# First hand-synchronised version of the fused two-layer GroupNorm and attention kernel, with split-precision matmuls and a batch-pipelined schedule over all five engines

A Trainium2 kernel in raw Bass, reviewed for correctness before it was run.

## The reference

~~~python
import numpy as np
import jax
import jax.numpy as jnp
def _softmax(x, axis=-1):
    return jax.nn.softmax(x, axis=axis)
def _gelu(x):
    return jax.nn.gelu(x, approximate=True)
def _silu(x):
    return jax.nn.silu(x)
def _sigmoid(x):
    return jax.nn.sigmoid(x)
def _layernorm(x, axis=-1, eps=1e-05):
    m = jnp.mean(x, axis=axis, keepdims=True)
    v = jnp.var(x, axis=axis, keepdims=True)
    return (x - m) / jnp.sqrt(v + eps)
def _scatter_add(tgt, idx, src, axis=0):
    return tgt.at[idx].add(src)
def _segment_sum(src, seg, n):
    return jax.ops.segment_sum(src, seg, n)
kernel_name = 'mk_conv_seq_d2_conv_nhwc256_r4_544317'
def setup_inputs(seed: int=0):
    np.random.seed(seed)
    _w = jnp.asarray
    def _rec_inputs():
        import jax
        import jax.numpy as jnp
        _gk = jax.random.key(seed)
        x = -0.0002928 + 1 * jax.random.normal(jax.random.fold_in(_gk, 1), (4, 16, 16, 64), jnp.float32)
        return x
    x = _rec_inputs()
    def _L0_conv_setup():
        import jax, jax.numpy as jnp
        import numpy as np
        N_GROUPS = 8
        N_HEADS = 4
        EPS = 1e-05
        def _group_norm(x, scale, bias):
            B, H, W, C = x.shape
            g = N_GROUPS
            xg = x.reshape(B, H, W, g, C // g)
            mean = xg.mean(axis=(1, 2, 4), keepdims=True)
            var = xg.var(axis=(1, 2, 4), keepdims=True)
            xn = ((xg - mean) * jax.lax.rsqrt(var + EPS)).reshape(B, H, W, C)
            return xn * scale + bias
        key = jax.random.key(seed)
        ks = jax.random.split(key, 4)
        B, H, W, C = (4, 16, 16, 64)
        x = jax.random.normal(ks[0], (B, H, W, C), dtype=jnp.float32)
        gn_scale = jnp.ones((C,), dtype=jnp.float32)
        gn_bias = jnp.zeros((C,), dtype=jnp.float32)
        w_qkv = jax.random.normal(ks[1], (C, 3 * C), dtype=jnp.float32) * C ** (-0.5)
        w_out = jax.random.normal(ks[2], (C, C), dtype=jnp.float32) * C ** (-0.5)
        b_out = jnp.zeros((C,), dtype=jnp.float32)
        return {'x': x, 'gn_scale': gn_scale, 'gn_bias': gn_bias, 'w_qkv': w_qkv, 'w_out': w_out, 'b_out': b_out}
    _L0_conv_all = _L0_conv_setup()
    _L0_conv_in = {k: v for k, v in _L0_conv_all.items() if k in ('gn_scale', 'gn_bias', 'w_qkv', 'w_out', 'b_out')}
    del _L0_conv_all
    def _L1_conv_setup():
        import jax, jax.numpy as jnp
        import numpy as np
        UNITS = 64
        GROUPS = 8
        EPS = 0.001
        def group_norm(x, gamma, beta, groups=GROUPS, eps=EPS):
            B, H, W, C = x.shape
            xg = x.reshape(B, H, W, groups, C // groups)
            mean = xg.mean(axis=(1, 2, 4), keepdims=True)
            var = xg.var(axis=(1, 2, 4), keepdims=True)
            xn = (xg - mean) * jax.lax.rsqrt(var + eps)
            xn = xn.reshape(B, H, W, C)
            return xn * gamma + beta
        key = jax.random.key(seed)
        ks = jax.random.split(key, 10)
        B, H, W, C = (4, 16, 16, UNITS)
        s = 1.0 / np.sqrt(C)
        x = jax.random.normal(ks[0], (B, H, W, C), dtype=jnp.float32)
        return {'x': x, 'gamma': jnp.ones((C,), jnp.float32), 'beta': jnp.zeros((C,), jnp.float32), 'Wq': jax.random.uniform(ks[1], (C, C), jnp.float32, -s, s), 'bq': jnp.zeros((C,), jnp.float32), 'Wk': jax.random.uniform(ks[2], (C, C), jnp.float32, -s, s), 'bk': jnp.zeros((C,), jnp.float32), 'Wv': jax.random.uniform(ks[3], (C, C), jnp.float32, -s, s), 'bv': jnp.zeros((C,), jnp.float32), 'Wp': jax.random.uniform(ks[4], (C, C), jnp.float32, -1e-05, 1e-05), 'bp': jnp.zeros((C,), jnp.float32)}
    _L1_conv_all = _L1_conv_setup()
    _L1_conv_in = {k: v for k, v in _L1_conv_all.items() if k in ('gamma', 'beta', 'Wq', 'bq', 'Wk', 'bk', 'Wv', 'bv', 'Wp', 'bp')}
    del _L1_conv_all
    return {'x': x, 'L0_conv_gn_scale': _L0_conv_in['gn_scale'], 'L0_conv_gn_bias': _L0_conv_in['gn_bias'], 'L0_conv_w_qkv': _L0_conv_in['w_qkv'], 'L0_conv_w_out': _L0_conv_in['w_out'], 'L0_conv_b_out': _L0_conv_in['b_out'], 'L1_conv_gamma': _L1_conv_in['gamma'], 'L1_conv_beta': _L1_conv_in['beta'], 'L1_conv_Wq': _L1_conv_in['Wq'], 'L1_conv_bq': _L1_conv_in['bq'], 'L1_conv_Wk': _L1_conv_in['Wk'], 'L1_conv_bk': _L1_conv_in['bk'], 'L1_conv_Wv': _L1_conv_in['Wv'], 'L1_conv_bv': _L1_conv_in['bv'], 'L1_conv_Wp': _L1_conv_in['Wp'], 'L1_conv_bp': _L1_conv_in['bp']}
def reference(x, L0_conv_gn_scale, L0_conv_gn_bias, L0_conv_w_qkv, L0_conv_w_out, L0_conv_b_out, L1_conv_gamma, L1_conv_beta, L1_conv_Wq, L1_conv_bq, L1_conv_Wk, L1_conv_bk, L1_conv_Wv, L1_conv_bv, L1_conv_Wp, L1_conv_bp):
    import jax
    import jax.numpy as jnp
    def _L0_conv_ref(x, gn_scale, gn_bias, w_qkv, w_out, b_out):
        import jax, jax.numpy as jnp
        import numpy as np
        N_GROUPS = 8
        N_HEADS = 4
        EPS = 1e-05
        def _group_norm(x, scale, bias):
            B, H, W, C = x.shape
            g = N_GROUPS
            xg = x.reshape(B, H, W, g, C // g)
            mean = xg.mean(axis=(1, 2, 4), keepdims=True)
            var = xg.var(axis=(1, 2, 4), keepdims=True)
            xn = ((xg - mean) * jax.lax.rsqrt(var + EPS)).reshape(B, H, W, C)
            return xn * scale + bias
        B, H, W, C = x.shape
        hd = C // N_HEADS
        scale = C ** (-0.5)
        xn = _group_norm(x, gn_scale, gn_bias)
        qkv = jnp.einsum('bhwc,cd->bhwd', xn, w_qkv)
        qkv = qkv.reshape(B, H * W, N_HEADS, 3 * hd)
        q, k, v = jnp.split(qkv, 3, axis=-1)
        atten = jnp.einsum('bihd,bjhd->bijh', q, k) * scale
        atten = jax.nn.softmax(atten, axis=2)
        res = jnp.einsum('bijh,bjhd->bihd', atten, v)
        res = res.reshape(B, H, W, C)
        res = jnp.einsum('bhwc,cd->bhwd', res, w_out) + b_out
        return res + xn
    def _L1_conv_ref(x, gamma, beta, Wq, bq, Wk, bk, Wv, bv, Wp, bp):
        import jax, jax.numpy as jnp
        import numpy as np
        UNITS = 64
        GROUPS = 8
        EPS = 0.001
        def group_norm(x, gamma, beta, groups=GROUPS, eps=EPS):
            B, H, W, C = x.shape
            xg = x.reshape(B, H, W, groups, C // groups)
            mean = xg.mean(axis=(1, 2, 4), keepdims=True)
            var = xg.var(axis=(1, 2, 4), keepdims=True)
            xn = (xg - mean) * jax.lax.rsqrt(var + eps)
            xn = xn.reshape(B, H, W, C)
            return xn * gamma + beta
        B, H, W, C = x.shape
        scale = jnp.float32(C) ** (-0.5)
        xn = group_norm(x, gamma, beta)
        n = H * W
        xf = xn.reshape(B, n, C)
        q = xf @ Wq + bq
        k = xf @ Wk + bk
        v = xf @ Wv + bv
        attn = jnp.einsum('bnc,bmc->bnm', q, k) * scale
        attn = jax.nn.softmax(attn, axis=-1)
        out = jnp.einsum('bnm,bmc->bnc', attn, v)
        out = out @ Wp + bp
        return xn + out.reshape(B, H, W, C)
    def _gn(v, G=32, eps=1e-05):
        B_, H_, W_, C_ = v.shape
        g = v.reshape(B_, H_, W_, G, C_ // G)
        m = jnp.mean(g, axis=(1, 2, 4), keepdims=True)
        s = jnp.var(g, axis=(1, 2, 4), keepdims=True)
        return ((g - m) / jnp.sqrt(s + eps)).reshape(v.shape)
    def _ln_c(v, eps=1e-06):
        m = jnp.mean(v, axis=-1, keepdims=True)
        s = jnp.var(v, axis=-1, keepdims=True)
        return (v - m) / jnp.sqrt(s + eps)
    def _ln_t(v, eps=1e-05):
        m = jnp.mean(v, axis=-1, keepdims=True)
        s = jnp.var(v, axis=-1, keepdims=True)
        return (v - m) / jnp.sqrt(s + eps)
    def _to_tokens(v):
        B_, H_, W_, C_ = v.shape
        return v.reshape(B_, H_ * W_, C_)
    def _from_tokens(t, like):
        return t.reshape(like.shape)
    x = _L0_conv_ref(x, L0_conv_gn_scale, L0_conv_gn_bias, L0_conv_w_qkv, L0_conv_w_out, L0_conv_b_out)
    x = _L1_conv_ref(x, L1_conv_gamma, L1_conv_beta, L1_conv_Wq, L1_conv_bq, L1_conv_Wk, L1_conv_bk, L1_conv_Wv, L1_conv_bv, L1_conv_Wp, L1_conv_bp)
    return x
_drawn_inputs = setup_inputs
def setup_inputs(seed=0):
    import zlib
    import numpy as np
    out = dict(_drawn_inputs(seed))
    spreads = {'L0_conv_gn_scale': (1.0, 0.2),
     'L0_conv_gn_bias': (0.0, 0.1),
     'L0_conv_b_out': (0.0, 0.1),
     'L1_conv_gamma': (1.0, 0.2),
     'L1_conv_beta': (0.0, 0.1),
     'L1_conv_bq': (0.0, 2.0),
     'L1_conv_bk': (0.0, 0.8),
     'L1_conv_bv': (0.0, 2.0),
     'L1_conv_bp': (0.0, 0.1)}
    factors = {'L1_conv_Wq': 64.0, 'L1_conv_Wk': 64.0, 'L1_conv_Wv': 64.0, 'L1_conv_Wp': 64.0}
    for name, (base, spread) in spreads.items():
        noise = np.random.default_rng([zlib.crc32(name.encode()), seed]).standard_normal(out[name].shape)
        drawn = base * np.exp(spread * noise) if base else spread * noise
        out[name] = jnp.asarray(drawn.astype(out[name].dtype))
    for name, factor in factors.items():
        out[name] = (out[name] * factor).astype(out[name].dtype)
    return out
~~~

## The kernel

A first version; none has passed the check yet.

The kernel runs both GroupNorm-plus-attention layers for four images without leaving the chip, in raw engine programs with explicit semaphores. The q, k and v projections and the scores use float32r matmuls on hi/lo splits of weights and activations, so near-fp32 accuracy is kept at the faster rate; probabilities times values stay in fp32. Scores are formed twice, once with queries on partitions for the row maximum and once transposed with the negated maximum added by a matmul, so that exp can write the operand of the value product directly. A seven-round software pipeline overlaps projection, maxima, softmax and the second layer across images, using a four-bank PSUM ring and four dedicated banks.

~~~python
from contextlib import ExitStack
import numpy as np
import concourse.bass as bass
from concourse import mybir
F32 = mybir.dt.float32
F32R = mybir.dt.float32r
ALU = mybir.AluOpType
ACT = mybir.ActivationFunctionType
AX_X = mybir.AxisListType.X
B, N, C = 4, 256, 64
HALF = 128
HEADS = 4
HD = C // HEADS
PAIRS = HEADS // 2
GROUPS = 8
SCALE = float(C) ** -0.5
EPS0, EPS1 = 1e-5, 1e-3
HW = 32
RING = 4
_cols = {}
_width = [0]
def _place(name, width):
    _cols[name] = (_width[0], _width[0] + width)
    _width[0] += width
for _n, _w in (("ident", 128), ("group", C), ("vec", 16)):
    _place(_n, _w)
END_A = _width[0]
for _n, _w in (("qk", 4 * 128), ("v0", C), ("out0", C)):
    _place(_n, _w)
END_B = _width[0]
for _n, _w in (("q1", 128), ("k1", 128), ("eye2", C), ("sel", 2 * 128), ("ones", 128),
               ("v1t", 128), ("p1", C), ("bp", C)):
    _place(_n, _w)
WIDTH = _width[0]
(V_SCALE0, V_BIAS0, V_BOUT, V_SCALE1, V_BIAS1, V_BQ, V_BK, V_BV, V_QMASK, V_KMASK) = range(10)
def tokens(dram):
    return dram.rearrange("b h w c -> b (h w) c").rearrange("b (p t) c -> p b (t c)", t=2)
def build(nc, x, params, out):
    with ExitStack() as ctx:
        def sb(name, shape, dt=F32):
            return ctx.enter_context(nc.sbuf_tensor(name, shape, dt))
        def sem(name):
            return ctx.enter_context(nc.semaphore(name))
        par = sb("par", [128, WIDTH])
        def P(name):
            a, z = _cols[name]
            return par[:, a:z]
        def V(i, rows=C):
            a = _cols["vec"][0] + i
            return par[0:rows, a:a + 1]
        xin = sb("xin", [128, B, HALF])
        wqk_h, wqk_l = sb("wqk_h", [128, 4, 128], F32R), sb("wqk_l", [128, 4, 128], F32R)
        wv0_h, wv0_l = sb("wv0_h", [128, C], F32R), sb("wv0_l", [128, C], F32R)
        wq1_h, wq1_l = sb("wq1_h", [128, 128], F32R), sb("wq1_l", [128, 128], F32R)
        wk1_h, wk1_l = sb("wk1_h", [128, 128], F32R), sb("wk1_l", [128, 128], F32R)
        wvn_h = sb("wvn_h", [128, 2, C], F32R)
        wvp_l = sb("wvp_l", [128, C], F32R)
        sel = sb("sel", [128, PAIRS, 128], F32R)
        ones = sb("ones", [128, 128], F32R)
        row = sb("row", [1, C])
        ones_row = sb("ones_row", [1, 128])
        half = sb("half", [C, B])
        bn = sb("bn", [C, B, 6])
        mv = sb("mv", [C, B, 2])
        dev = sb("dev", [C, B])
        spread = sb("spread", [C, B])
        nmean = sb("nmean", [C, B])
        var = sb("var", [C, B])
        rstd = sb("rstd", [C, B])
        sc = sb("sc", [C, B])
        tb = sb("tb", [C, B])
        bn1, mv1 = sb("bn1", [C, 6]), sb("mv1", [C, 2])
        small1 = sb("small1", [C, 8])
        xn0 = sb("xn0", [C, B, N])
        xs0 = sb("xs0", [128, B, N], F32R)
        qs = sb("qs", [128, 2, PAIRS, N], F32R)
        ks = sb("ks", [128, 2, PAIRS, N], F32R)
        v0 = sb("v0", [128, B, 2, HEADS, HW])
        nmax = sb("nmax", [128, HEADS, 2])
        mcol = sb("mcol", [128, 2, 128], F32R)
        mrow = sb("mrow", [128, 2, N], F32R)
        pt = sb("pt", [128, 2, HEADS, 2, N])
        ot = sb("ot", [128, N])
        rden = sb("rden", [128, 8])
        rn = sb("rn", [128, 8, 32])
        rt = sb("rt", [128, N])
        y1 = sb("y1", [C, N])
        xn1 = sb("xn1", [C, N])
        xs1 = sb("xs1", [128, N], F32R)
        qs1 = sb("qs1", [128, N], F32R)
        kh1, kl1 = sb("kh1", [128, N], F32R), sb("kl1", [128, N], F32R)
        vn = sb("vn", [128, 2, 2, C + 1])
        nmax1 = sb("nmax1", [128, 2])
        mcol1 = sb("mcol1", [128, 2, 2], F32R)
        mrow1 = sb("mrow1", [2, N], F32R)
        pt1 = sb("pt1", [128, 2, N])
        rden1 = sb("rden1", [128, 2])
        res = sb("res", [128, B, 2, C])
        ring = [ctx.enter_context(nc.psum_tensor(f"ring{i}", [128, 2, N], F32)) for i in range(RING)]
        bank_q = ctx.enter_context(nc.psum_tensor("bank_q", [128, 512], F32))
        bank_k = ctx.enter_context(nc.psum_tensor("bank_k", [128, 512], F32))
        bank_m = ctx.enter_context(nc.psum_tensor("bank_m", [128, 512], F32))
        bank_o = ctx.enter_context(nc.psum_tensor("bank_o", [128, 512], F32))
        x_in = [sem(f"x_in{i}") for i in range(2)]
        a_in, b_in, c_in = sem("a_in"), sem("b_in"), sem("c_in")
        out_sent = sem("out_sent")
        xt_ready = sem("xt_ready")
        hop_ready = sem("hop_ready")
        spread_ready = sem("spread_ready")
        rstd_ready = sem("rstd_ready")
        xn_ready = sem("xn_ready")
        xhi_ready = sem("xhi_ready")
        xs_ready = sem("xs_ready")
        w0_hi, w0_lo = sem("w0_hi"), sem("w0_lo")
        w1_hi, w1_lo = sem("w1_hi"), sem("w1_lo")
        const_ready = sem("const_ready")
        q_made, k_made, v_made = sem("q_made"), sem("k_made"), sem("v_made")
        q_hi, k_hi = sem("q_hi"), sem("k_hi")
        q_ready, k_ready, v_ready = sem("q_ready"), sem("k_ready"), sem("v_ready")
        s_made = sem("s_made")
        s_max = sem("s_max")
        mcol_ready, mrow_made = sem("mcol_ready"), sem("mrow_made")
        t_made = sem("t_made")
        exp_done = sem("exp_done")
        pv_made = sem("pv_made")
        rt_ready = sem("rt_ready")
        y_made = sem("y_made")
        o_read = sem("o_read")
        m_read = sem("m_read")
        xn1_ready, xhi1_ready, xs1_ready = sem("xn1_ready"), sem("xhi1_ready"), sem("xs1_ready")
        q1_made, k1_made = sem("q1_made"), sem("k1_made")
        q1_hi, k1_hi, vn_ready = sem("q1_hi"), sem("k1_hi"), sem("vn_ready")
        q1_ready, k1_ready = sem("q1_ready"), sem("k1_ready")
        s1_made, s1_max = sem("s1_made"), sem("s1_max")
        mcol1_ready, mrow1_made = sem("mcol1_ready"), sem("mrow1_made")
        t1_made, exp1_done, pv1_made = sem("t1_made"), sem("exp1_done"), sem("pv1_made")
        wvp_made, wvp_hi, wvp_ready = sem("wvp_made"), sem("wvp_hi"), sem("wvp_ready")
        dve_step = sem("dve_step")
        ROUNDS = range(-2, B + 1)
        ring_order = [("X", b) for b in range(B)]
        q_order, k_order, m_order, o_order = [("WV", 0)], [], [("H0", 0), ("H0", 1)], []
        for r in ROUNDS:
            b, n, m, l = r, r + 1, r + 2, r - 1
            for h in range(HEADS):
                ring_order += [("S", n, h)] * (0 <= n < B) + [("T", b, h)] * (0 <= b < B)
            ring_order += [("S1", l), ("T1", l)] * (0 <= l < B)
            q_order += [("QV1", l)] * (0 <= l < B) + [("Q", m), ("V", m)] * (m < B)
            k_order += [("K1", l)] * (0 <= l < B) + [("K", m)] * (m < B)
            m_order += ([("H1", l, 0), ("H1", l, 1)] * (0 <= l < B) + [("MR", n)] * (0 <= n < B)
                        + [("MR1", l)] * (0 <= l < B))
            o_order += [("PV", b), ("Y", b)] * (0 <= b < B) + [("PV1", l)] * (0 <= l < B)
        read_by = {"X": xn_ready, "S": s_max, "T": exp_done, "S1": s1_max, "T1": exp1_done,
                   "WV": wvp_ready, "Q": q_ready, "V": v_ready, "QV1": q1_ready, "K": k_ready, "K1": k1_ready}
        def m_reads(*key):
            return m_order.index(key) + 1
        def o_reads(*key):
            return o_order.index(key) + 1
        def bank(*key):
            return ring[ring_order.index(key) % RING]
        def wait_bank(pe, order, *key):
            i = order.index(key) - (RING if order is ring_order else 1)
            if i < 0:
                return
            if order is m_order:
                pe.wait_ge(m_read, i + 1)
            elif order is o_order:
                pe.wait_ge(o_read, i + 1)
            else:
                kind, b, *h = order[i]
                pe.wait_ge(read_by[kind], b * HEADS + h[0] + 1 if h else b + 1)
        block = ctx.enter_context(nc.Block())
        @block.sync
        def _(sp):
            for i in range(2):
                sp.dma_start(xin[:, 2 * i:2 * i + 2, :], tokens(x)[:, 2 * i:2 * i + 2, :]).then_inc(x_in[i], 16)
            sp.dma_start(par[:, END_B:WIDTH], params[:, END_B:WIDTH]).then_inc(c_in, 16)
            for b in range(B):
                sp.wait_ge(o_read, o_reads("PV1", b))
                sp.dma_start(tokens(out)[:, b, :], res[:, b, :, :].rearrange("p t c -> p (t c)")).then_inc(out_sent, 16)
            sp.wait_ge(out_sent, 16 * B)
        @block.gpsimd
        def _(pool):
            nc.gpsimd.memset(half[:], -0.5).then_inc(const_ready, 1)
            nc.gpsimd.memset(rn[:], 0.0).then_inc(const_ready, 1)
            nc.gpsimd.memset(mcol[:].bitcast(F32), 0.0).then_inc(const_ready, 1)
            nc.gpsimd.memset(v0[:], 1.0).then_inc(const_ready, 1)
            nc.gpsimd.memset(vn[:], 1.0).then_inc(const_ready, 1)
            nc.gpsimd.memset(ones_row[:], 1.0).then_inc(const_ready, 1)
            pool.wait_ge(const_ready, 1)
            pool.wait_ge(m_read, m_reads("H0", 1))
            nc.gpsimd.tensor_tensor(rstd[:], var[:], half[:], ALU.pow).then_inc(rstd_ready, 1)
            for b in range(B):
                pool.wait_ge(m_read, m_reads("H1", b, 1))
                nc.gpsimd.tensor_tensor(small1[:, 3:4], small1[:, 2:3], half[:, 0:1], ALU.pow).then_inc(rstd_ready, 1)
        @block.scalar
        def _(act):
            act.dma_start(par[:, 0:END_A], params[:, 0:END_A]).then_inc(a_in, 16)
            act.dma_start(par[:, END_A:END_B], params[:, END_A:END_B]).then_inc(b_in, 16)
            act.wait_ge(b_in, 16)
            nc.scalar.copy(wqk_h[:], P("qk").rearrange("p (m c) -> p m c", m=4)).then_inc(w0_hi, 1)
            nc.scalar.copy(wv0_h[:], P("v0")).then_inc(w0_hi, 1)
            def x_hi(b):
                act.wait_ge(xn_ready, b + 1)
                nc.scalar.copy(xs0[0:C, b, :], xn0[:, b, :]).then_inc(xhi_ready, 1)
            def qk_hi(b):
                if b >= 2:
                    act.wait_ge(t_made, HEADS * (b - 1))
                act.wait_ge(q_made, b + 1)
                nc.scalar.copy(qs[:, b % 2, :, :], bank_q[:, :].rearrange("p (m n) -> p m n", m=PAIRS)).then_inc(q_hi, 1)
                act.wait_ge(k_made, b + 1)
                nc.scalar.copy(ks[:, b % 2, :, :], bank_k[:, :].rearrange("p (m n) -> p m n", m=PAIRS)).then_inc(k_hi, 1)
            def v_copy(b):
                act.wait_ge(const_ready, 4)
                act.wait_ge(v_made, b + 1)
                nc.scalar.copy(v0[:, b, :, :, 0:HD],
                               bank_q[:, 0:2 * C].rearrange("p (t h d) -> p t h d", t=2, h=HEADS)).then_inc(v_ready, 1)
            def exp(b, h):
                act.wait_ge(t_made, HEADS * b + h + 1)
                if b >= 2:
                    act.wait_ge(pv_made, b - 1)
                nc.scalar.activation(pt[:, b % 2, h, :, :], bank("T", b, h)[:, :, :], ACT.Exp,
                                     scale=SCALE).then_inc(exp_done, 1)
            def x_hi1(b):
                act.wait_ge(xn1_ready, b + 1)
                if b >= 1:
                    act.wait_ge(k1_made, b)
                nc.scalar.copy(xs1[0:C, :], xn1[:, :]).then_inc(xhi1_ready, 1)
            def qkv_hi1(b):
                act.wait_ge(q1_made, b + 1)
                if b >= 1:
                    act.wait_ge(pv1_made, b)
                nc.scalar.activation(qs1[0:C, :], bank_q[0:C, 0:N], ACT.Identity, bias=V(V_BQ)).then_inc(q1_hi, 1)
                act.wait_ge(const_ready, 5)
                if b >= 1:
                    act.wait_ge(o_read, o_reads("PV1", b - 1))
                nc.scalar.copy(vn[:, :, :, 0:C], bank_q[:, N:2 * N].rearrange("p (t g c) -> p t g c", t=2, g=2)).then_inc(vn_ready, 1)
                act.wait_ge(k1_made, b + 1)
                nc.scalar.activation(kh1[:, :], bank_k[:, 0:N], ACT.Identity, bias=V(V_BK, 128)).then_inc(k1_hi, 1)
            def exp1(b):
                act.wait_ge(t1_made, b + 1)
                if b >= 1:
                    act.wait_ge(pv1_made, b)
                nc.scalar.activation(pt1[:, :, :], bank("T1", b)[:, :, :], ACT.Exp, scale=SCALE).then_inc(exp1_done, 1)
            def weights1_hi():
                act.wait_ge(c_in, 16)
                nc.scalar.copy(wq1_h[:], P("q1")).then_inc(w1_hi, 1)
                nc.scalar.copy(wk1_h[:], P("k1")).then_inc(w1_hi, 1)
                nc.scalar.copy(wvn_h[:, 1, :], P("eye2")).then_inc(w1_hi, 1)
                nc.scalar.copy(sel[:], P("sel").rearrange("p (m c) -> p m c", m=PAIRS)).then_inc(w1_hi, 1)
                nc.scalar.copy(ones[:], P("ones")).then_inc(w1_hi, 1)
                act.wait_ge(wvp_made, 1)
                nc.scalar.copy(wvn_h[:, 0, :], bank_q[:, 256:256 + C]).then_inc(wvp_hi, 1)
            x_hi(0)
            weights1_hi()
            for b in range(1, B):
                x_hi(b)
            for r in ROUNDS:
                b, n, m, l = r, r + 1, r + 2, r - 1
                if 0 <= l < B:
                    x_hi1(l)
                if 0 <= b < B:
                    exp(b, 0)
                    exp(b, 1)
                if 0 <= l < B:
                    qkv_hi1(l)
                if 0 <= b < B:
                    exp(b, 2)
                    exp(b, 3)
                if m < B:
                    qk_hi(m)
                    v_copy(m)
                if 0 <= l < B:
                    exp1(l)
        @block.vector
        def _(dve):
            steps = [0]
            def then(ins):
                ins.then_inc(dve_step, 1)
                steps[0] += 1
                dve.wait_ge(dve_step, steps[0])
            for b in range(B):
                dve.wait_ge(xt_ready, b + 1)
                then(nc.vector.bn_stats(bn[:, b, :], bank("X", b)[0:C, 0, :]))
                ins = nc.vector.bn_aggr(mv[:, b, :], bn[:, b, :])
                if b < B - 1:
                    then(ins)
            ins.then_inc(spread_ready, 1)
            dve.wait_ge(spread_ready, 1)
            dve.wait_ge(hop_ready, 1)
            nc.vector.tensor_tensor(dev[:], mv[:, :, 0], bank_m[0:C, 0:B], ALU.subtract).then_inc(m_read, 1)
            dve.wait_ge(m_read, 1)
            then(nc.vector.tensor_tensor(spread[:], dev[:], dev[:], ALU.mult))
            nc.vector.tensor_tensor(spread[:], spread[:], mv[:, :, 1], ALU.add).then_inc(spread_ready, 1)
            then(nc.vector.tensor_tensor(nmean[:], dev[:], mv[:, :, 0], ALU.subtract))
            dve.wait_ge(hop_ready, 2)
            nc.vector.tensor_scalar(var[:], bank_m[0:C, 0:B], EPS0, None, ALU.add).then_inc(m_read, 1)
            dve.wait_ge(a_in, 16)
            dve.wait_ge(rstd_ready, 1)
            then(nc.vector.tensor_scalar(sc[:], rstd[:], V(V_SCALE0), None, ALU.mult))
            then(nc.vector.tensor_tensor(tb[:], nmean[:], sc[:], ALU.mult))
            then(nc.vector.tensor_scalar(tb[:], tb[:], V(V_BIAS0), None, ALU.add))
            def x_norm(b):
                nc.vector.tensor_scalar(xn0[:, b, :], bank("X", b)[0:C, 0, :],
                                        sc[:, b:b + 1], tb[:, b:b + 1], ALU.mult, ALU.add).then_inc(xn_ready, 1)
            def x_lo(b):
                dve.wait_ge(xhi_ready, b + 1)
                nc.vector.tensor_tensor(xs0[C:128, b, :], xn0[:, b, :], xs0[0:C, b, :].bitcast(F32),
                                        ALU.subtract).then_inc(xs_ready, 1)
            def weights0_lo():
                dve.wait_ge(w0_hi, 2)
                nc.vector.tensor_tensor(wqk_l[:], P("qk").rearrange("p (m c) -> p m c", m=4),
                                        wqk_h[:].bitcast(F32), ALU.subtract).then_inc(w0_lo, 1)
                nc.vector.tensor_tensor(wv0_l[:], P("v0"), wv0_h[:].bitcast(F32), ALU.subtract).then_inc(w0_lo, 1)
            def weights1_lo():
                dve.wait_ge(w1_hi, 5)
                nc.vector.tensor_tensor(wq1_l[:], P("q1"), wq1_h[:].bitcast(F32), ALU.subtract).then_inc(w1_lo, 1)
                nc.vector.tensor_tensor(wk1_l[:], P("k1"), wk1_h[:].bitcast(F32), ALU.subtract).then_inc(w1_lo, 1)
                dve.wait_ge(wvp_hi, 1)
                nc.vector.tensor_tensor(wvp_l[:], bank_q[:, 256:256 + C], wvn_h[:, 0, :].bitcast(F32),
                                        ALU.subtract)
                nc.vector.tensor_tensor(row[:], bank_q[0:1, 384:384 + C], P("bp")[0:1, :], ALU.add).then_inc(wvp_ready, 1)
            def qk_lo(b):
                for hi, lo, src, dst, mask in ((q_hi, q_ready, bank_q, qs, V_QMASK), (k_hi, k_ready, bank_k, ks, V_KMASK)):
                    dve.wait_ge(hi, b + 1)
                    nc.vector.scalar_tensor_tensor(dst[:, b % 2, :, :], dst[:, b % 2, :, :].bitcast(F32), V(mask, 128),
                                                   src[:, :].rearrange("p (m n) -> p m n", m=PAIRS),
                                                   ALU.mult, ALU.add).then_inc(lo, 1)
            def smax(b, h):
                dve.wait_ge(s_made, HEADS * b + h + 1)
                if h == 0 and b >= 1:
                    dve.wait_ge(mcol_ready, 2 * b)
                nc.vector.tensor_reduce(nmax[:, h, :], bank("S", b, h)[:, :, :], AX_X, ALU.max, negate=True).then_inc(s_max, 1)
            def max_cols(b):
                dve.wait_ge(s_max, HEADS * (b + 1))
                dve.wait_ge(const_ready, 3)
                if b >= 1:
                    dve.wait_ge(mrow_made, b)
                src = nmax[:, :, :].rearrange("q (p s) t -> q p s t", s=2)
                dst = mcol[:, :, :].rearrange("q t (s r) -> q t s r", s=2)
                for part in range(2):
                    for s in range(2):
                        d = dst[:, :, s, part:part + 3:2].rearrange("q t p -> q p t")
                        if part == 0:
                            ins = nc.vector.tensor_copy(d, src[:, :, s, :])
                        else:
                            hi = dst[:, :, s, 0:3:2].rearrange("q t p -> q p t").bitcast(F32)
                            ins = nc.vector.tensor_tensor(d, src[:, :, s, :], hi, ALU.subtract)
                    ins.then_inc(mcol_ready, 1)
                    if part == 0:
                        dve.wait_ge(mcol_ready, 2 * b + 1)
            def max_rows(b):
                dve.wait_ge(mrow_made, b + 1)
                if b >= 2:
                    dve.wait_ge(t_made, HEADS * (b - 1))
                nc.vector.tensor_copy(mrow[:, b % 2, :], bank_m[:, 0:N]).then_inc(m_read, 1)
            def norm_out(b):
                dve.wait_ge(pv_made, b + 1)
                nc.vector.transpose(ot[:], bank_o[:, 0:N]).then_inc(o_read, 1)
                dve.wait_ge(o_read, o_reads("PV", b))
                blocks = ot[:, :].rearrange("p (k r) -> p k r", r=32)
                then(nc.vector.reciprocal(rden[:, :], blocks[:, :, HD]))
                dve.wait_ge(const_ready, 2)
                then(nc.vector.tensor_tensor(rn[:, :, 0:HD], blocks[:, :, 0:HD],
                                             rden[:, :].unsqueeze(2).broadcast_to([128, 8, HD]), ALU.mult))
                if b >= 1:
                    dve.wait_ge(y_made, b)
                nc.vector.transpose(rt[:], rn[:, :, :].rearrange("p k r -> p (k r)")).then_inc(rt_ready, 1)
            def residual(b):
                dve.wait_ge(y_made, b + 1)
                nc.vector.scalar_tensor_tensor(y1[:, :], bank_o[0:C, 0:N], V(V_BOUT), xn0[:, b, :],
                                               ALU.add, ALU.add).then_inc(o_read, 1)
                dve.wait_ge(o_read, o_reads("Y", b))
            def stats1(b):
                then(nc.vector.bn_stats(bn1[:], y1[:, :]))
                nc.vector.bn_aggr(mv1[:], bn1[:]).then_inc(spread_ready, 1)
                dve.wait_ge(spread_ready, 2 * b + 3)
            def stats1_spread(b):
                dve.wait_ge(hop_ready, 2 * b + 3)
                nc.vector.tensor_tensor(small1[:, 0:1], mv1[:, 0:1], bank_m[0:C, 0:1], ALU.subtract).then_inc(m_read, 1)
                dve.wait_ge(m_read, m_reads("H1", b, 0))
                nc.vector.scalar_tensor_tensor(small1[:, 1:2], small1[:, 0:1], small1[:, 0:1], mv1[:, 1:2],
                                               ALU.mult, ALU.add).then_inc(spread_ready, 1)
                then(nc.vector.tensor_tensor(small1[:, 6:7], small1[:, 0:1], mv1[:, 0:1], ALU.subtract))
            def stats1_var(b):
                dve.wait_ge(hop_ready, 2 * b + 4)
                nc.vector.tensor_scalar(small1[:, 2:3], bank_m[0:C, 0:1], EPS1, None, ALU.add).then_inc(m_read, 1)
            def x_norm1(b):
                dve.wait_ge(rstd_ready, b + 2)
                then(nc.vector.tensor_scalar(small1[:, 4:5], small1[:, 3:4], V(V_SCALE1), None, ALU.mult))
                then(nc.vector.scalar_tensor_tensor(small1[:, 5:6], small1[:, 6:7], small1[:, 4:5], V(V_BIAS1),
                                                    ALU.mult, ALU.add))
                if b >= 1:
                    dve.wait_ge(xs1_ready, b)
                nc.vector.tensor_scalar(xn1[:, :], y1[:, :], small1[:, 4:5], small1[:, 5:6],
                                        ALU.mult, ALU.add).then_inc(xn1_ready, 1)
            def x_lo1(b):
                dve.wait_ge(xhi1_ready, b + 1)
                nc.vector.tensor_tensor(xs1[C:128, :], xn1[:, :], xs1[0:C, :].bitcast(F32),
                                        ALU.subtract).then_inc(xs1_ready, 1)
            def qk_lo1(b):
                dve.wait_ge(vn_ready, b + 1)
                dve.wait_ge(q1_hi, b + 1)
                nc.vector.scalar_tensor_tensor(qs1[C:128, :], bank_q[0:C, 0:N], V(V_BQ), qs1[0:C, :].bitcast(F32),
                                               ALU.add, ALU.subtract).then_inc(q1_ready, 1)
                dve.wait_ge(k1_hi, b + 1)
                nc.vector.scalar_tensor_tensor(kl1[:, :], bank_k[:, 0:N], V(V_BK, 128), kh1[:, :].bitcast(F32),
                                               ALU.add, ALU.subtract).then_inc(k1_ready, 1)
            def smax1(b):
                dve.wait_ge(s1_made, b + 1)
                nc.vector.tensor_reduce(nmax1[:, :], bank("S1", b)[:, :, :], AX_X, ALU.max, negate=True).then_inc(s1_max, 1)
                dve.wait_ge(s1_max, b + 1)
                if b >= 1:
                    dve.wait_ge(mrow1_made, b)
                then(nc.vector.tensor_copy(mcol1[:, :, 0], nmax1[:, :]))
                nc.vector.tensor_tensor(mcol1[:, :, 1], nmax1[:, :], mcol1[:, :, 0].bitcast(F32),
                                        ALU.subtract).then_inc(mcol1_ready, 1)
            def max_rows1(b):
                dve.wait_ge(mrow1_made, b + 1)
                nc.vector.tensor_copy(mrow1[:, :], bank_m[0:2, 0:N]).then_inc(m_read, 1)
            def final(b):
                dve.wait_ge(pv1_made, b + 1)
                o1 = bank_o[:, 0:2 * (C + 1)].rearrange("p (t c) -> p t c", t=2)
                then(nc.vector.reciprocal(rden1[:, :], o1[:, :, C]))
                for t in range(2):
                    ins = nc.vector.scalar_tensor_tensor(res[:, b, t, :], o1[:, t, 0:C], rden1[:, t:t + 1],
                                                   vn[:, t, 1, 0:C], ALU.mult, ALU.add)
                ins.then_inc(o_read, 1)
            x_norm(0)
            weights0_lo()
            x_lo(0)
            for b in range(1, B):
                x_norm(b)
            weights1_lo()
            for b in range(1, B):
                x_lo(b)
            for r in ROUNDS:
                b, n, m, l = r, r + 1, r + 2, r - 1
                if 0 <= l < B:
                    stats1(l)
                if 0 <= n < B:
                    smax(n, 0)
                if 0 <= l < B:
                    stats1_spread(l)
                if 0 <= n < B:
                    smax(n, 1)
                if 0 <= l < B:
                    stats1_var(l)
                    x_norm1(l)
                if 0 <= n < B:
                    smax(n, 2)
                if 0 <= l < B:
                    x_lo1(l)
                if 0 <= n < B:
                    smax(n, 3)
                    max_cols(n)
                if 0 <= l < B:
                    qk_lo1(l)
                if 0 <= n < B:
                    max_rows(n)
                if m < B:
                    qk_lo(m)
                if 0 <= l < B:
                    smax1(l)
                if 0 <= b < B:
                    norm_out(b)
                if 0 <= l < B:
                    max_rows1(l)
                if 0 <= b < B:
                    residual(b)
                if 0 <= l < B:
                    final(l)
        @block.tensor
        def _(pe):
            def x_transpose(b):
                pe.wait_ge(x_in[b // 2], 16)
                for t in range(2):
                    mm = pe.transpose(bank("X", b)[0:C, 0, t * HALF:(t + 1) * HALF], xin[:, b, C * t:C * (t + 1)], P("ident"))
                mm.then_inc(xt_ready, 1)
            def qk(b):
                pe.wait_ge(w0_lo, 2)
                pe.wait_ge(xs_ready, b + 1)
                for dst, first, made, order, kind in ((bank_q, 0, q_made, q_order, "Q"), (bank_k, 2, k_made, k_order, "K")):
                    wait_bank(pe, order, kind, b)
                    for p in range(PAIRS):
                        o = dst[:, p * N:(p + 1) * N]
                        pe.matmul(o, wqk_h[:, first + p, :], xs0[:, b, :], start=True, stop=False)
                        mm = pe.matmul(o, wqk_l[:, first + p, :], xs0[:, b, :], start=False, stop=True)
                    mm.then_inc(made, 1)
            def v(b):
                wait_bank(pe, q_order, "V", b)
                for t in range(2):
                    o = bank_q[:, t * C:(t + 1) * C]
                    x_t = xs0[:, b, t * HALF:(t + 1) * HALF]
                    pe.matmul(o, x_t, wv0_h[:, :], start=True, stop=False)
                    mm = pe.matmul(o, x_t, wv0_l[:, :], start=False, stop=True)
                mm.then_inc(v_made, 1)
            def rows(h):
                return slice(64 * (h % 2), 64 * (h % 2) + 64)
            def scores(b, h):
                if h == 0:
                    pe.wait_ge(q_ready, b + 1)
                    pe.wait_ge(k_ready, b + 1)
                wait_bank(pe, ring_order, "S", b, h)
                for t in range(2):
                    mm = pe.matmul(bank("S", b, h)[:, t, :], qs[rows(h), b % 2, h // 2, t * HALF:(t + 1) * HALF],
                                   ks[rows(h), b % 2, h // 2, :], start=True, stop=True)
                mm.then_inc(s_made, 1)
            def max_rows(b):
                pe.wait_ge(mcol_ready, 2 * b + 2)
                wait_bank(pe, m_order, "MR", b)
                for t in range(2):
                    mm = pe.transpose(bank_m[:, t * HALF:(t + 1) * HALF], mcol[:, t, :].bitcast(F32), P("ident"))
                mm.then_inc(mrow_made, 1)
            def scores_t(b, h):
                if h == 0:
                    pe.wait_ge(m_read, m_reads("MR", b))
                    pe.wait_ge(w1_hi, 5)
                wait_bank(pe, ring_order, "T", b, h)
                o = bank("T", b, h)
                pe.matmul(o[:, :, :], sel[rows(h), h // 2, :],
                          mrow[rows(h), b % 2, :].unsqueeze(1).broadcast_to([64, 2, N]), start=True, stop=False)
                for t in range(2):
                    mm = pe.matmul(o[:, t, :], ks[rows(h), b % 2, h // 2, t * HALF:(t + 1) * HALF],
                                   qs[rows(h), b % 2, h // 2, :], start=False, stop=(t == 1))
                mm.then_inc(t_made, 1)
            def pv(b):
                pe.wait_ge(v_ready, b + 1)
                pe.wait_ge(exp_done, HEADS * (b + 1))
                wait_bank(pe, o_order, "PV", b)
                for t in range(2):
                    for h in range(HEADS):
                        mm = pe.matmul(bank_o[HW * h:HW * (h + 1), 0:N], v0[:, b, t, h, :], pt[:, b % 2, h, t, :],
                                       start=(t == 0), stop=(t == 1))
                mm.then_inc(pv_made, 1)
            def y(b):
                pe.wait_ge(rt_ready, b + 1)
                wait_bank(pe, o_order, "Y", b)
                pe.matmul(bank_o[0:C, 0:N], P("out0"), rt[:, :], start=True, stop=True).then_inc(y_made, 1)
            def hop(b, k):
                pe.wait_ge(spread_ready, 2 * b + 3 + k)
                wait_bank(pe, m_order, "H1", b, k)
                src = mv1[:, 0:1] if k == 0 else small1[:, 1:2]
                pe.matmul(bank_m[0:C, 0:1], P("group")[0:C, :], src, start=True, stop=True).then_inc(hop_ready, 1)
            def qkv1(b):
                pe.wait_ge(w1_lo, 2)
                pe.wait_ge(const_ready, 6)
                pe.wait_ge(wvp_ready, 1)
                pe.wait_ge(xs1_ready, b + 1)
                wait_bank(pe, q_order, "QV1", b)
                for t in range(2):
                    x_t = xs1[:, t * HALF:(t + 1) * HALF]
                    o = bank_q[:, N + t * 2 * C:N + (t + 1) * 2 * C]
                    pe.matmul(o, x_t, wvn_h[:, :, :].rearrange("p g c -> p (g c)"), start=True, stop=False)
                    pe.matmul(o[:, 0:C], x_t, wvp_l[:, :], start=False, stop=False)
                    pe.matmul(o[:, C:2 * C], ones_row[0:1, :], row[0:1, :], start=False, stop=True)
                pe.matmul(bank_q[:, 0:N], wq1_h[:, :], xs1[:, :], start=True, stop=False)
                pe.matmul(bank_q[:, 0:N], wq1_l[:, :], xs1[:, :], start=False, stop=True).then_inc(q1_made, 1)
                wait_bank(pe, k_order, "K1", b)
                pe.matmul(bank_k[:, 0:N], wk1_h[:, :], xs1[:, :], start=True, stop=False)
                pe.matmul(bank_k[:, 0:N], wk1_l[:, :], xs1[:, :], start=False, stop=True).then_inc(k1_made, 1)
            def scores1(b):
                pe.wait_ge(q1_ready, b + 1)
                pe.wait_ge(k1_ready, b + 1)
                wait_bank(pe, ring_order, "S1", b)
                for t in range(2):
                    o, q_t = bank("S1", b)[:, t, :], qs1[:, t * HALF:(t + 1) * HALF]
                    pe.matmul(o, q_t, kh1[:, :], start=True, stop=False)
                    mm = pe.matmul(o, q_t, kl1[:, :], start=False, stop=True)
                mm.then_inc(s1_made, 1)
            def max_rows1(b):
                pe.wait_ge(mcol1_ready, b + 1)
                wait_bank(pe, m_order, "MR1", b)
                for t in range(2):
                    mm = pe.transpose(bank_m[0:2, t * HALF:(t + 1) * HALF], mcol1[:, t, :].bitcast(F32), P("ident"))
                mm.then_inc(mrow1_made, 1)
            def scores1_t(b):
                pe.wait_ge(m_read, m_reads("MR1", b))
                wait_bank(pe, ring_order, "T1", b)
                o = bank("T1", b)
                pe.matmul(o[:, :, :], ones[0:2, :], mrow1[:, :].unsqueeze(1).broadcast_to([2, 2, N]),
                          start=True, stop=False)
                for t in range(2):
                    pe.matmul(o[:, t, :], kh1[:, t * HALF:(t + 1) * HALF], qs1[:, :], start=False, stop=False)
                    mm = pe.matmul(o[:, t, :], kl1[:, t * HALF:(t + 1) * HALF], qs1[:, :], start=False, stop=(t == 1))
                mm.then_inc(t1_made, 1)
            def pv1(b):
                pe.wait_ge(vn_ready, b + 1)
                pe.wait_ge(exp1_done, b + 1)
                wait_bank(pe, o_order, "PV1", b)
                for t in range(2):
                    o = bank_o[:, t * (C + 1):(t + 1) * (C + 1)]
                    for j in range(2):
                        mm = pe.matmul(o, pt1[:, j, t * HALF:(t + 1) * HALF], vn[:, j, 0, :],
                                       start=(j == 0), stop=(j == 1))
                mm.then_inc(pv1_made, 1)
            pe.wait_ge(a_in, 16)
            for b in range(B):
                x_transpose(b)
            for k, src in ((0, mv[:, :, 0]), (1, spread[:, :])):
                pe.wait_ge(spread_ready, k + 1)
                pe.matmul(bank_m[0:C, 0:B], P("group")[0:C, :], src, start=True, stop=True).then_inc(hop_ready, 1)
            pe.wait_ge(c_in, 16)
            pe.matmul(bank_q[:, 256:256 + C], P("v1t")[0:C, :], P("p1")[0:C, :], start=True, stop=True)
            pe.matmul(bank_q[0:1, 384:384 + C], V(V_BV), P("p1")[0:C, :], start=True, stop=True).then_inc(wvp_made, 1)
            for r in ROUNDS:
                b, n, m, l = r, r + 1, r + 2, r - 1
                if 0 <= l < B:
                    hop(l, 0)
                if 0 <= n < B:
                    scores(n, 0)
                if 0 <= b < B:
                    scores_t(b, 0)
                if 0 <= l < B:
                    hop(l, 1)
                if 0 <= n < B:
                    scores(n, 1)
                if 0 <= b < B:
                    scores_t(b, 1)
                if 0 <= n < B:
                    scores(n, 2)
                if 0 <= b < B:
                    scores_t(b, 2)
                if 0 <= n < B:
                    scores(n, 3)
                if 0 <= b < B:
                    scores_t(b, 3)
                if 0 <= l < B:
                    qkv1(l)
                if 0 <= n < B:
                    max_rows(n)
                if m < B:
                    qk(m)
                    v(m)
                if 0 <= l < B:
                    scores1(l)
                if 0 <= b < B:
                    pv(b)
                if 0 <= l < B:
                    max_rows1(l)
                    scores1_t(l)
                if 0 <= b < B:
                    y(b)
                if 0 <= l < B:
                    pv1(l)
def kernel(x, L0_conv_gn_scale, L0_conv_gn_bias, L0_conv_w_qkv, L0_conv_w_out, L0_conv_b_out,
           L1_conv_gamma, L1_conv_beta, L1_conv_Wq, L1_conv_bq, L1_conv_Wk, L1_conv_bk,
           L1_conv_Wv, L1_conv_bv, L1_conv_Wp, L1_conv_bp):
    import concourse.bacc as bacc
    from concourse.bass_utils import run_bass_kernel_spmd
    params = np.zeros((128, WIDTH), np.float32)
    def put(name, value, rows=slice(0, 128)):
        a, z = _cols[name]
        params[rows, a:z] = value
    def twice(w):
        return np.concatenate([w, w], axis=0)
    put("ident", np.eye(128))
    size = C // GROUPS
    put("group", np.kron(np.eye(GROUPS), np.full((size, size), 1.0 / size)), slice(0, C))
    for i, vec in ((V_SCALE0, L0_conv_gn_scale), (V_BIAS0, L0_conv_gn_bias), (V_BOUT, L0_conv_b_out),
                   (V_SCALE1, L1_conv_gamma), (V_BIAS1, L1_conv_beta), (V_BQ, L1_conv_bq),
                   (V_BK, L1_conv_bk), (V_BV, L1_conv_bv)):
        params[:, _cols["vec"][0] + i] = twice(np.asarray(vec))
    part = np.arange(128) % 64 // HD
    params[:, _cols["vec"][0] + V_QMASK] = np.where(part >= 2, -1.0, 0.0)
    params[:, _cols["vec"][0] + V_KMASK] = np.where(part % 2 == 1, -1.0, 0.0)
    qkv = np.asarray(L0_conv_w_qkv).reshape(C, HEADS, 3, HD)
    stacks = [np.repeat(qkv[:, 2 * p:2 * p + 2, i, None, :], 4, axis=2).reshape(C, 128)
              for i in range(2) for p in range(PAIRS)]
    put("qk", twice(np.concatenate(stacks, axis=1)))
    put("v0", twice(qkv[:, :, 2, :].reshape(C, C)))
    w_out = np.zeros((HEADS, 32, C), np.float32)
    w_out[:, 0:HD, :] = np.asarray(L0_conv_w_out).reshape(HEADS, HD, C)
    put("out0", w_out.reshape(128, C))
    for name, w in (("q1", L1_conv_Wq), ("k1", L1_conv_Wk)):
        put(name, np.tile(np.asarray(w), (2, 2)))
    put("eye2", twice(np.eye(C)))
    picks = np.zeros((2, 64, PAIRS, 128), np.float32)
    for p in range(PAIRS):
        picks[:, 2 * p:2 * p + 2, p, :] = 1.0
    put("sel", picks.reshape(128, PAIRS * 128))
    put("ones", 1.0)
    put("v1t", np.tile(np.asarray(L1_conv_Wv).T, (2, 2)))
    put("p1", twice(np.asarray(L1_conv_Wp)))
    put("bp", np.asarray(L1_conv_bp)[None, :], slice(0, 1))
    arrays = {"x_dram": np.ascontiguousarray(x), "params_dram": params}
    nc = bacc.Bacc("TRN2", target_bir_lowering=False, num_devices=1)
    ins = [nc.dram_tensor(n, a.shape, mybir.dt.from_np(a.dtype), kind="ExternalInput").ap() for n, a in arrays.items()]
    out = nc.dram_tensor("out_0_dram", (B, 16, 16, C), F32, kind="ExternalOutput").ap()
    build(nc, ins[0], ins[1], out)
    return run_bass_kernel_spmd(nc, [arrays], core_ids=[0]).results[0]["out_0_dram"]
~~~

## The check

The check is the build for the chip, then a run in the instruction-level simulator with its race detector on. The run must end, and the outputs must be finite and agree with the reference within bounds. The ways it can end:

A. it passes
B. a data race: two accesses to the same memory (SBUF, PSUM or DRAM) that nothing orders, a PSUM bank conflict among them
C. a semaphore race: a wait that different increments can meet, or an increment or clear that is not ordered with a wait and can change what the wait sees
D. deadlock or hang: instructions wait on each other for ever, whether the build finds the cycle, the simulator stops, or the run times out
E. NaN or inf turns up in an output or on the way
F. wrong values: finite, but they differ from the reference by more than the check allows
G. a read of memory that was never written or still holds another tile's data, or an access out of bounds
H. the build refuses the kernel: no space, an operand or instruction that the hardware rules do not allow, or a check of the builder such as low-precision accumulation
I. the chip stops the program with an error

## The review, before the run

**PSUM budget.** Four `ring` tensors of [128, 2, 256] fp32 and four of [128, 512] fill exactly eight banks.

**Ring order.** The list `ring_order` matches PE issue order: X0–X3, then per round S(n,h), T(b,h) alternating, then S1, T1. In a full round T(b,2) needs exp(b,0), and S1 needs smax(n,2). The next S(n,1) needs `s1_max`, and the next T(b,1) needs `exp1_done`. The short rounds -1, 0, 3 and 4 also resolve; S1(3) falls on T(3,2).

**bank_q, bank_k.** The order is WV, then QV1(l), Q(m), V(m). ACT reads first and DVE second. `q1_ready` follows `dve.wait_ge(vn_ready, b + 1)`, so ACT and DVE never meet in the bank.

**bank_m, bank_o.** DVE is the only reader. Its order (H1,0; H1,1; MR; MR1 and PV; Y; PV1) equals the list order, so the indices in `m_read` and `o_read` hold.

**Deadlock.** ACT blocks in `qkv_hi1(l)` until `qkv1(l)`, which PE issues after T(b,3). T(b,3) needs only exp(b,1), already issued. `x_hi1(l)` needs both hops. `hop(l,1)` comes after T(b,0), whose bank was freed in the previous round. `qk_hi(m)` waits for `t_made` 4(m-1), reached before `qk(m)`. No cycle was found.

**Counts.** `spread_ready` and `hop_ready` start at 2 and rise by two per image, matching `2 * b + 3` and `2 * b + 4`. `rstd_ready` is b+2. The `const_ready` thresholds follow the memset order. Each semaphore has one producing engine or one DMA, except `out_sent`, waited on only at its total of 64.

**Reuse.**
- `qs`, `ks` and `mrow` (two deep) are guarded by `t_made`; `pt` by `pv_made, b - 1`.
- `xs1` is guarded by `k1_made`; `qs1`, `kh1` and `pt1` by `pv1_made`; `vn` by `o_reads("PV1", b - 1)`.
- `mrow1` and `kl1` have no direct guard, but `pv1_made` orders them through in-order PE and ACT.
- DVE read-after-write goes through `then` or a round trip.
- ACT never waits on `a_in`, but `xn_ready` carries that order before it reads `V(V_BQ)`.

**Accumulation flags.** The Trainium skill's PSUM page says a starting matmul clears written-bits over its bank and quadrants, not data. Sequential groups in `qk`, `v`, `qkv1` and `pv1` each finish before the next start. In `pv`, four groups are open together, but each lies in its own 32-partition quadrant. `scores_t` starts over all 512 columns and then adds both halves.

**Layout.** Replicas give q as hi,hi,lo,lo and k as hi,lo,hi,lo, so 64 rows yield all four products. The maximum lands on row 64s + 2p + part, which `picks` selects. The DVE 32×32 transpose puts the denominator in column 16 of each block. `rn` is zeroed beyond 16, and `out0` is padded to match. Output uses the same `tokens` view as input.

**Uninitialised reads.** `mcol`, `rn`, `v0` and `vn` are memset before partial writes. Every PSUM range read was written.

**Numerics.** Second-layer logits reach the thousands, so single float32r would fail. The hi/lo pairs carry about fp32 precision. An error in the row maximum cancels in the normalisation. Folding Wv·Wp and bv·Wp + bp is algebraically exact.

**Least trusted.** The doubtful place is `bank_o[HW * h:HW * (h + 1), 0:N]`. An fp32 matmul with 32 output columns lands at partitions 0, 32, 64 and 96, with no explicit tile position. The skill's TensorE page allows all four starts, but the builder must infer them and the simulator must keep written-bits per quadrant. After that come `ALU.pow` in a GpSimd `tensor_tensor`, the positional axis and op in `tensor_reduce`, and float32r outputs from ACT and DVE. None of these can be closed from the code alone, and they put most of the remaining risk on the build.

A 0.55, B 0.07, C 0.03, D 0.04, E 0.03, F 0.09, G 0.03, H 0.15, I 0.01

Forecast: A.

## The result

The version passed the check.

## Why

The check shows one passing run and no run with a part removed. The reasons below are therefore read from the code, and every slip named is not run.

**Four open groups in `pv`.** The loop runs `t` outside `h`, so four accumulation groups are open in `bank_o` at once. The output `bank_o[HW * h:HW * (h + 1), 0:N]` with `HW = 32` gives each head one 32-partition quadrant. The Trainium skill's PSUM page says a starting matmul clears written-bits over its bank and the quadrants it writes, so no head clears another's. Two heads in one quadrant at different columns would let the later start drop the earlier head's `t = 0` half.

**One start for two halves in `scores_t`.** The broadcast matmul of `mrow` starts over all 512 columns, and both score matmuls use `start=False`. If the second half started its own group, it would lose its added maximum, and exp would see unshifted scores.

**Ring reuse.** `bank` and `wait_bank` both work from `ring_order`, so PE must issue the calls that share a bank in the list's order. In a full round the order is S0 T0 S1 T1 S2 T2 S3 T3, then the second layer's S1 and T1. Counting four back, T(b,2) waits for exp(b,0), and the next round's S(n,1) waits for `s1_max`. Swapping two PE calls that share a bank without changing the list would make one of them wait for the reader of a call that PE has not yet issued.

**ACT and DVE on one bank.** ACT takes the hi part of `bank_q` or `bank_k` first. DVE follows on `q_hi`, `k_hi`, `q1_hi`, `k1_hi` or `wvp_hi`. ACT's `vn` copy comes after `q1_hi`, so `dve.wait_ge(vn_ready, b + 1)` is needed as well. Without it DVE could read `bank_q` during that copy, which is a bank conflict.

**Single buffers.**
- `y1` is rewritten by `residual(b)`, which comes after `x_lo1(l)` with l = b-1 has waited on `xhi1_ready`; ACT raises that after its own wait on `xn1_ready`, the increment of `x_norm1(l)`.
- `mrow1` is rewritten after `mrow1_made` reaches b+1. PE raises that only after the previous image's `scores1_t`, because matmuls complete in order.
- `kl1` is written after `k1_hi`, which ACT gives after `act.wait_ge(pv1_made, b)`.
- `wvp_l` is written with no increment of its own. `wvp_ready` on the next DVE instruction covers it, provided DVE completes in order.

**Parameter DMAs.** PE reads `P("out0")` without waiting on `b_in`. It has waited on `w0_lo`, which follows `w0_hi`, which follows `act.wait_ge(b_in, 16)`. The ACT biases are covered through `xn_ready`, since DVE waits on `a_in` before normalising.

**Layout.** The maximum of pair p, half s and part lands on row 64s + 2p + part, which `picks[:, 2 * p:2 * p + 2, p, :] = 1.0` selects. `V_QMASK` and `V_KMASK` give hi,hi,lo,lo against hi,lo,hi,lo. Where the mask is 0, the in-place write stores the source again, rounded to hi. Exchanging one pattern would repeat some products and lose others.

**Numerics.** Both layers carry hi and lo parts. The row maximum comes from the other score layout, but one shift reaches both numerator and denominator, so a small mismatch cancels.

**Not settled.** The pass does not show how much margin the values had, nor whether the lo parts were needed. It also does not show which guards are redundant.

## On a chip

A simulator pass leaves open how the chip rounds float32r operands and how accurate `ALU.pow` on GpSimd is; nothing shown settles either. For Exp, the Trainium skill's ScalarE page reports measured errors of up to 165 ULP.

## The review in hindsight

The forecast was right. What decided it was the count of ring positions against PE issue order, together with the walk through the waits of one full round. "T(b,2) needs exp(b,0), and S1 needs smax(n,2)" and "The next S(n,1) needs `s1_max`" can both be recounted from `ring_order`. The `pv` paragraph applied the per-quadrant rule to the one place with several groups open, and the pass agrees.

The builder questions it left open, which were the output at partitions 0, 32, 64 and 96, `ALU.pow`, the positional `tensor_reduce` arguments and the float32r outputs, could not be closed from the code. The build accepted all of them.

The reuse list has gaps. It does not mention `y1`, `xn1` or the `wvp_l` write that carries no increment. It covers `mrow1` by a long chain through `pv1_made`, although `dve.wait_ge(mrow1_made, b + 1)` already closes it, because PE completes matmuls in order.

## What to carry to other kernels

When a wait is derived from a list of bank uses, check that the list matches the engine's real issue order, then count back by the ring depth for the full rounds and for the short first and last ones. When several PSUM groups, each with its own start, are open at once, check that each has its own bank or its own 32-partition quadrant, since a starting matmul clears written-bits over that whole area. For a buffer with no guard of its own, write out the chain of waits that covers it.
